# A change to a kernel

A Trainium2 kernel in raw Bass. Each change is traced through the code before it is run; then its result is given, and at the end why.

## The inputs

From the reference program:

~~~python
kernel_name = 'mk_xattn_ffn_d4_seqx_r8_8e31cc'
~~~

The reference program's inputs, by name, type and shape:

~~~text
x: float32 [32, 128, 128]
ctx_2048: float32 [32, 128, 256]
itok_Bx1_68_817: int32 [32, 1]
mask_BxS2_if0: int32 [32, 128]
mask_BxS2_ik0: int32 [32, 128]
mask_BxS2_fk1: float32 [32, 128]
L0_xattn_b: float32 [128]
L0_ffn_w1: float32 [8, 128, 512]
L0_ffn_w2: float32 [8, 512, 128]
L1_xattn_W_in: float32 [128, 128]
L1_xattn_b_in: float32 [128]
L1_xattn_g_res: float32 [128]
L1_xattn_g_init: float32 [256]
L1_ffn_attention_mask: float32 [4, 1, 512, 512]
L1_ffn_position_ids: int32 [4, 512]
L1_ffn_router_w: float32 [128, 1]
L1_ffn_router_b: float32 [1]
L1_ffn_wq: float32 [128, 128]
L1_ffn_wk: float32 [128, 128]
L1_ffn_wv: float32 [128, 128]
L1_ffn_wo: float32 [128, 128]
L1_ffn_w1: float32 [128, 512]
L1_ffn_w2: float32 [512, 128]
L1_ffn_ln1: float32 [128]
L1_ffn_ln2: float32 [128]
L2_xattn_b: float32 [1]
L2_ffn_w1: float32 [512, 128]
L2_ffn_conv_w: float32 [512, 1, 3]
L2_ffn_conv_b: float32 [512]
L2_ffn_w2: float32 [128, 512]
L3_xattn_W_src: float32 [256, 256]
L3_xattn_b_src: float32 [256]
L3_xattn_W_tgt: float32 [128, 128]
L3_xattn_b_tgt: float32 [128]
L3_xattn_W_out: float32 [128, 256]
L3_xattn_b_out: float32 [128]
L3_ffn_norm1_w: float32 [128]
L3_ffn_norm2_w: float32 [128]
L3_ffn_Wq: float32 [128, 128]
L3_ffn_Wdkv: float32 [64, 128]
L3_ffn_Wuk: float32 [128, 64]
L3_ffn_Wuv: float32 [128, 64]
L3_ffn_Wo: float32 [128, 128]
L3_ffn_ln_g: float32 [64]
L3_ffn_ln_b: float32 [64]
L3_ffn_gate_w: float32 [4, 128]
L3_ffn_gate_b: float32 [4]
L3_ffn_W1: float32 [4, 512, 128]
L3_ffn_b1: float32 [4, 512]
L3_ffn_W2: float32 [4, 128, 512]
L3_ffn_b2: float32 [4, 128]
~~~

## The kernel

This version passes the check below. Parts that the changes do not touch are left out, as marked.

~~~python
import itertools
from contextlib import ExitStack
import numpy as np
import concourse.bass as bass
from concourse import mybir
F32 = mybir.dt.float32
BF16 = mybir.dt.bfloat16
I32 = mybir.dt.int32
ALU = mybir.AluOpType
ACT = mybir.ActivationFunctionType
AX = mybir.AxisListType
B, S, D = 32, 128, 128
C = 2 * D
# ... lines 14 to 28 left out
def steps(engine, count, work):
    last = max(lag for lag, _ in work)
    def step(items):
        for lag, stage in work:
            if lag in items:
                stage(*items[lag])
    whole_steps(engine, count, last, step)
# ... lines 36 to 38 left out
def wait_reuse(engine, signal, item, depth, per_item=1):
    if isinstance(item, int) and item < depth:
        return
    semaphore, begun = signal
    engine.wait_ge(semaphore, item * per_item + (begun - (depth - 1) * per_item))
class Link:
    def __init__(self, engine, signal, item, per_item):
        self.engine, self.per_item, self.n = engine, per_item, 0
        self.sem, begun = signal
# ... lines 48 to 71 left out
class Seq:
    def __init__(self, engine, signal, counts):
        self.engine, self.sem, self.counts = engine, signal, counts
# ... lines 75 to 77 left out
    def count(self, instruction):
        self.counts[self.sem] = self.counts.get(self.sem, 0) + 1
# ... lines 80 to 83 left out
def build(nc, t_in, out):
    with ExitStack() as ctx_:
        sems = {}
        def sem(name):
            if name not in sems:
                sems[name] = ctx_.enter_context(nc.semaphore(name))
            return sems[name]
        begun = {}
        def after(name, n=0):
            return sem(name), n + begun.get(name, 0)
# ... lines 94 to 96 left out
        ctx_all = sb("ctx_all", [S, B, C])
        q_all = sb("q_all", [S, B, D])
        kv_all = sb("kv_all", [S, B, C])
        ident = sb("ident", [128, 128])
# ... lines 101 to 112 left out
        ps = ctx_.enter_context(nc.psum_tensor("ps", [128, 8, 512], F32))
# ... lines 114 to 123 left out
        probs = sb("probs", [128, 2, 16 * 128])
# ... lines 125 to 149 left out
        def moments_vector(dve, kind, stats=None, n=B, beside=None):
            c = moments_taken["v"] = moments_taken.get("v", 0) + 1
# ... lines 152 to 163 left out
            if beside == "ctx":
# ... lines 165 to 182 left out
        def table_for(act, function):
            act.wait_ge(sem("ones_set"), 1)
            at = moments_taken["table"] = moments_taken.get("table", -1) + 1
            nc.scalar.activation(table_junk[:, at:at + 1], ones[:, 0:1], function)
        def moments_scalar(act, n=B):
            c = moments_taken["s"] = moments_taken.get("s", 0) + 1
# ... lines 189 to 191 left out
        def norm(dst, b, k=None):
            return nc.vector.tensor_scalar(dst, x_all[:, b, :], mean_all[:, bass.ts(b, 1)], inv_all[:, bass.ts(b, 1)],
# ... lines 194 to 244 left out
        def done(engine, name, item, count, each=1):
# ... lines 246 to 250 left out
        def attention_vector(dve, L, count, heads, normalise, post):
# ... lines 252 to 324 left out
            def add_post(b, k):
                dve.wait_ge(*after("last_turned" if L in LOW else "first_turned", b + 8))
                stream = {"L1": x1_tiles, "L3": x_all, "L4": z_all}[L]
                dst = stream[:, b, :]
                nc.vector.tensor_tensor(dst, dst, product_at(L), ALU.add).then_inc(sem("x_updated"), 1)
# ... lines 330 to 363 left out
        def attention_gpsimd(pool, L, count, heads, raw):
# ... lines 365 to 387 left out
            def copy_v(b, k):
                src = ctx_all[:, b, D:C] if raw else kv_all[:, b, D:C]
# ... lines 390 to 396 left out
            def cut(b, k, u):
                part = probs[:, k % 2, 8 * u * 128:8 * (u + 1) * 128].rearrange("p (h q) -> p h q", h=8)
# ... lines 399 to 409 left out
            steps(pool, count, work)
        def attention_scalar(act, L, count, heads, raw, post):
# ... lines 412 to 432 left out
            def exps(b, k, u):
                done(act, "weighted", b - 2, count)
                bias = bias_col[:, BIASES.index(L), bass.ts(b, 1)] if L in BIASES else 0.0
                if final_jobs(L) == 1:
                    act.wait_ge(*after("scores", b * 2 + 2))
                    pair = 2 * final_pair(b)
                    nc.scalar.activation(probs[:, k % 2, 0:4 * N].rearrange("p (a n) -> p a n", a=2),
                                         ps[:, pair:pair + 2, 0:2 * N], ACT.Exp, bias=bias).then_inc(sem("probs_ready"), 1)
                    return
                if final_jobs(L) == 4:
                    for g in (2 * u, 2 * u + 1):
                        act.wait_ge(*after("scores", b * 4 + (g + 2) % 4 + 1))
                        nc.scalar.activation(probs[:, k % 2, N * g:N * (g + 1)], ps[:, final_bank(L, b, g), 0:N],
# ... lines 446 to 448 left out
                nc.scalar.activation(probs[:, k % 2, 2 * N * u:2 * N * (u + 1)].rearrange("p (a n) -> p a n", a=2),
# ... lines 450 to 454 left out
            def square(b, k):
# ... lines 456 to 458 left out
                nc.scalar.activation(q_all[:, 16 + 2 * (b % 8):18 + 2 * (b % 8), :].rearrange("p a d -> p (a d)"),
                                     ctx_all[:, b, :], ACT.Square, accum_out=ctx_sq[:, b:b + 1]
# ... lines 461 to 480 left out
        def attention_tensor(pe, L, count, heads, mask_parts, mask, post_w):
# ... lines 482 to 486 left out
            def key_rows(b):
                return ctx_all[:, b, 0:D] if raw else qk_tiles[:, b, 128:256] if L == "L1" else kv_all[:, b, 0:D]
# ... lines 489 to 507 left out
            def halves(r_item, s_item, u):
# ... lines 509 to 535 left out
                if r_item is not None:
# ... lines 537 to 557 left out
                    for i in range(per):
                        for g in r_groups:
                            bank, at = raw_at(L, b, g, N)
                            dst = ps[:, bank, at + 128 * i:at + 128 * i + 128]
                            last = nc.tensor.matmul(dst, qTm[rows_of(g), k, 128 * i:128 * i + 128], kT[rows_of(g), k, :],
# ... lines 563 to 565 left out
                if s_item is not None:
                    b, k = s_item
                    for i in range(per):
                        for g in s_groups:
                            bank, at = final_at(L, b, g, N)
                            dst = ps[:, bank, at + 128 * i:at + 128 * i + 128]
                            last = nc.tensor.matmul(dst, sel_max[rows_of(g), i, :], nmT[rows_of(g), k, :], start=False,
# ... lines 573 to 604 left out
            def turns(items):
# ... lines 606 to 629 left out
                def first_part():
# ... lines 631 to 641 left out
                    if post and item(7):
                        b, k = item(7)
                        done(pe, "o_scaled", b, count)
                        last = nc.tensor.transpose(ps[:, 6, 256:384], o_sb[:, k % 2, :], ident[:])
                    if item(1):
# ... lines 647 to 651 left out
                        nc.tensor.transpose(ps[:, 6, 0:128], query_rows(b, k), ident[:])
                        last = nc.tensor.transpose(ps[:, 6, 128:256], key_rows(b), ident[:])
# ... lines 654 to 683 left out
            def weighted(b, k):
# ... lines 685 to 692 left out
                for half in (1, 0):
# ... lines 694 to 698 left out
                    for i in range(deep):
                        for j in range(4):
                            h = half * G + deep * j + i
                            last = nc.tensor.matmul(ps[32 * j:32 * j + 32, 7, 128 * half:128 * half + 128],
                                                    v_tile(k % 2, heads, 4 * half + j, i),
                                                    probs[:, k % 2, 128 * h:128 * h + 128], start=i == 0,
                                                    stop=i == deep - 1)
                last.then_inc(sem("weighted"), 1)
            def step(items):
                second = 5 if BANKS[L] == "items" else 4
                if 2 in items or second in items:
                    halves(items.get(2), items.get(second), 0)
# ... lines 711 to 714 left out
                if 2 in items or 4 in items:
                    halves(items.get(2), items.get(4), 1)
# ... lines 717 to 743 left out
        route_tmp = probs[:, 0, 0:512].rearrange("p (k d) -> p k d", k=RING)
        route_row = probs[0:B, 1, 0:640]
# ... lines 746 to 760 left out
        mg = probs[:, 1, 1536:2048].rearrange("p (t s) -> p t s", t=TILES)
# ... lines 762 to 776 left out
        w_src = sb("w_src", [128, 2, 256])
# ... lines 778 to 793 left out
        z_all = ctx_all[:, 16:32, :].rearrange("p a b -> p (a b)").rearrange("p (b d) -> p b d", b=B)
        inv_ln = ctx_inv
        phase_no = {}
        def phase_end(engine):
            n = phase_no.get(engine, 0) + 1
            phase_no[engine] = n
            engine.drain().then_inc(sem("phase_done"), 1)
            engine.wait_ge(sem("phase_done"), 5 * n)
        def turn_rows(pe):
            def stage(b, k):
                pe.wait_ge(*after("normed", b + 1))
                wait_reuse(pe, after("rowT"), b, 2)
                nc.tensor.transpose(ps[:, k % 2, 0:128], row32[:, k % 2, :], ident[:]).then_inc(sem("turned"), 1)
            return stage
        def turn_x(pe):
            def stage(b, k):
                wait_reuse(pe, after("rowT"), b, 2)
                nc.tensor.transpose(ps[:, k % 2, 0:128], x_all[:, b, :], ident[:]).then_inc(sem("turned"), 1)
            return stage
        def take_rows(act, scale=1.0, dst=None):
            def stage(b, k):
                act.wait_ge(*after("turned", b + 1))
                wait_reuse(act, after("used"), b, 2)
                to = rowT[:, k % 2, :] if dst is None else dst(k)
                nc.scalar.activation(to, ps[:, k % 2, 0:128], ACT.Copy, scale=scale).then_inc(sem("rowT"), 1)
            return stage
# ... lines 820 to 834 left out
        def ffn0_vector(dve):
# ... lines 836 to 839 left out
            steps(dve, B, [(3, add), (4, lambda b, k: measure(dve, after("added"), b))])
# ... lines 841 to 843 left out
        def ffn0_scalar(act):
# ... lines 845 to 850 left out
            steps(act, B, [(1, take_rows(act))])
        def ffn0_tensor(pe):
# ... lines 853 to 862 left out
            steps(pe, B, [(1, turn_x(pe)), (2, multiply)])
# ... lines 864 to 902 left out
        def depool_scalar(act):
# ... lines 904 to 912 left out
            def norm_b(b, k):
# ... lines 914 to 922 left out
            steps(act, B, [(0, spread_lens), (3, norm_b), (4, take_matrix), (4, take_row)])
        def depool_gpsimd(pool):
            def take_patch(b, k):
                wait_reuse(pool, after("used"), b, 2)
                nc.gpsimd.tensor_tensor(patch[:, k % 2, :], ctx_all[:, b, 0:D], g_init[:],
                                        ALU.mult).then_inc(sem("dp_patch"), 1)
            steps(pool, B, [(3, take_patch)])
        def depool_tensor(pe):
# ... lines 931 to 945 left out
            def total(b, k):
# ... lines 947 to 950 left out
                dst = ps[:, 2 + k % 2, 0:128]
                nc.tensor.matmul(dst, rowT[:, k % 2, :], wg[:], start=True, stop=False)
                nc.tensor.matmul(dst, onesb[0:3, :], bias_rows[:, 0:128], start=False, stop=False)
                nc.tensor.matmul(dst, spread[:, k % 2, :], patch[:, k % 2, :], start=False,
                                 stop=True).then_inc(sem("used"), 1)
            def turn(b, k):
                pe.wait_ge(*after("normed", b + 1))
                wait_reuse(pe, after("rowT"), b, 1)
                nc.tensor.transpose(ps[:, 0, 0:128], row32[:, k % 2, :], ident[:]).then_inc(sem("turned"), 1)
            steps(pe, B, [(0, ends), (2, counts), (4, matrix), (4, turn), (5, total)])
        xd_all = q_all
        def route_vector(dve):
# ... lines 963 to 987 left out
            steps(dve, B, [(0, weigh)])
# ... lines 989 to 1008 left out
        def route_scalar(act):
            act.wait_ge(sem("rt_shift"), 1)
            def norm_b(b, k):
                nc.scalar.activation(xd_all[:, b, :], x_all[:, b, :], ACT.Identity, bias=shift_all[:, bass.ts(b, 1)],
                                     scale=inv_all[:, bass.ts(b, 1)]).then_inc(sem("rt_normed"), 1)
            steps(act, B, [(0, norm_b)])
            act.wait_ge(sem("ga_angles"), 1)
            nc.scalar.activation(small[:, 64:96], small[:, 0:32], ACT.Sin).then_inc(sem("ga_sines"), 1)
        def route_tensor(pe):
            pe.wait_ge(sem("rt_wcol"), 1)
            nc.tensor.matmul(ps[0:B, 4, 0:128], wcol[:], ident[:], start=True, stop=True).then_inc(sem("rt_wT"), 1)
            pe.wait_ge(sem("rt_coded"), 1)
            nc.tensor.matmul(ps[:, 5, 0:B], route_row[:, 384:512], ident[0:B, 0:B], start=True, stop=True)
            nc.tensor.matmul(ps[:, 5, B:2 * B], route_row[:, 512:640], ident[0:B, 0:B], start=True,
                             stop=True).then_inc(sem("rt_turned"), 1)
        qD, kvD = q_all, kv_all
        def gather_tensor(pe):
# ... lines 1026 to 1055 left out
            for T in range(TILES):
                last = nc.tensor.transpose(ps[:, 6, 128 * T:128 * T + 128], x1_rows[:, T, :], ident[:])
# ... lines 1058 to 1075 left out
        def gather_vector(dve):
# ... lines 1077 to 1110 left out
            m = probs[:, 0, 0:512].rearrange("p (t s) -> p t s", t=TILES)
# ... lines 1112 to 1118 left out
            for T in range(TILES):
# ... lines 1120 to 1124 left out
                a, c_, d, e = (probs[:, 1, 512 * (T % 2) + 128 * i:512 * (T % 2) + 128 * i + 128].rearrange(
# ... lines 1126 to 1137 left out
        hidden = probs[:, 0, :].rearrange("p (c t) -> p c t", c=4)
        pairT = probs[:, 1, 0:1024].rearrange("p (o t) -> p o t", o=2)
        def expand_tensor(pe):
            for o in range(2):
                for T in range(TILES):
                    pairs = pick_pair[:, o, 4 * T:4 * T + 4, :].rearrange("p h n -> p (h n)")
                    last = nc.tensor.transpose(ps[:, 4 + o, 128 * T:128 * T + 128], pairs, ident[:])
            last.then_inc(sem("ex_pickT"), 1)
            pe.wait_ge(sem("ex_normed"), 1)
            for T in range(TILES):
                last = nc.tensor.transpose(ps[:, 6, 128 * T:128 * T + 128], x1_rows[:, T, :], ident[:])
# ... lines 1149 to 1199 left out
                dve.wait_ge(sem("ex_scattered"), T + 1)
                part = x_all[:, T * PER_TILE:(T + 1) * PER_TILE, :].rearrange("p (j o) d -> p j (o d)", o=2)
                V.tensor_tensor(part, part, ps[:, 4 * (T % 2):4 * (T % 2) + 4, 0:256], ALU.add).then_inc(sem("ex_added"), 1)
                if T:
                    measure_tile(T - 1)
            measure_tile(TILES - 1)
        def bit_vector(dve):
            def norm_b(b, k):
                wait_reuse(dve, after("turned"), b, 2)
                link = Link(dve, after("link"), b, 6)
                m, r = mv[:, k % 2, :], row32[:, k % 2, :]
                yield link.count(norm(r, b))
                yield link.count(nc.vector.tensor_reduce(m[:, 3:4], r, AX.X, ALU.max, apply_absolute_value=True))
                yield link.count(nc.vector.tensor_scalar(m[:, 3:4], m[:, 3:4], 1e-5, 1.0 / 127.0, ALU.max, ALU.mult))
                yield link.count(nc.vector.reciprocal(m[:, 4:5], m[:, 3:4]))
                yield link.count(nc.vector.tensor_scalar(r, r, m[:, 4:5], MAGIC, ALU.mult, ALU.add))
                yield link.count(nc.vector.tensor_scalar(r, r, MAGIC, m[:, 3:4], ALU.subtract, ALU.mult))
                dve.sem_inc(sem("normed"), 1)
                link.end()
            def quantise(b, k):
                dve.wait_ge(sem("bt_silu"), b + 1)
                link = Link(dve, after("link2"), b, 5)
                h, r = probs[:, k % 2, 0:512], rank[:, k % 2, :]
                yield link.count(nc.vector.tensor_reduce(r[:, 0:1], h, AX.X, ALU.max, apply_absolute_value=True))
                yield link.count(nc.vector.tensor_scalar(r[:, 0:1], r[:, 0:1], 1e-5, 1.0 / 127.0, ALU.max, ALU.mult))
                yield link.count(nc.vector.reciprocal(r[:, 1:2], r[:, 0:1]))
                yield link.count(nc.vector.tensor_tensor(scale2[:, k:k + 1], r[:, 0:1], inv_w[:, 3:4], ALU.mult))
                yield link.count(nc.vector.tensor_scalar(h, h, r[:, 1:2], MAGIC, ALU.mult, ALU.add))
                wait_reuse(dve, after("bt_turned2"), b, 2)
                nc.vector.tensor_scalar(q2[:, k % 2, :], h, MAGIC, None, ALU.subtract).then_inc(sem("bt_quantised"), 1)
                link.end()
            def add(b, k):
                dve.wait_ge(sem("bt_out"), b + 1)
                nc.vector.scalar_tensor_tensor(x_all[:, b, :], ps[:, 6 + k % 2, 0:128], scale2[:, k:k + 1],
                                               x_all[:, b, :], ALU.mult, ALU.add).then_inc(sem("added"), 1)
                measure(dve, after("added"), b)
            def take2(b, k):
                dve.wait_ge(sem("bt_turned2"), b + 1)
                wait_reuse(dve, after("bt_out"), b, 2)
                nc.vector.tensor_copy(q2T[:, k % 2, :, :].rearrange("p c t -> p (c t)"),
                                      bank_b[4 + k % 2][:, 0:512]).then_inc(sem("bt_q2T"), 1)
            def step(items):
                in_turns(*([quantise(*items[3])] if 3 in items else []), *([norm_b(*items[0])] if 0 in items else []))
                if 4 in items:
                    take2(*items[4])
                if 5 in items:
                    add(*items[5])
            whole_steps(dve, B, 5, step)
        def bit_scalar(act):
            def silu(b, k):
                act.wait_ge(*after("used", b + 1))
                wait_reuse(act, after("bt_quantised"), b, 2)
                nc.scalar.activation(probs[:, k % 2, 0:512], ps[:, 2 + k % 2, :], ACT.Silu).then_inc(sem("bt_silu"), 1)
            table_for(act, ACT.Silu)
            steps(act, B, [(1, take_rows(act, dst=lambda k: xqT[:, k % 2, 1:129])), (2, silu)])
        def bit_tensor(pe):
            def hidden(b, k):
                pe.wait_ge(*after("rowT", b + 1))
                wait_reuse(pe, after("bt_silu"), b, 2)
                dst = ps[:, 2 + k % 2, :]
                nc.tensor.matmul(dst, onesb[0:3, :], bias_rows[:, 640:1152], start=True, stop=False)
                for tap in range(3):
                    last = nc.tensor.matmul(dst, xqT[:, k % 2, tap:tap + 128], tap_w[:, tap, :],
                                            start=False, stop=tap == 2)
                last.then_inc(sem("used"), 1)
            def turn2(b, k):
                pe.wait_ge(sem("bt_quantised"), b + 1)
                wait_reuse(pe, after("bt_q2T"), b, 2)
                for c in range(4):
                    last = nc.tensor.transpose(bank_b[4 + k % 2][:, 128 * c:128 * c + 128],
                                               q2[:, k % 2, 128 * c:128 * c + 128], identb[:])
                last.then_inc(sem("bt_turned2"), 1)
            def output(b, k):
                pe.wait_ge(sem("bt_q2T"), b + 1)
                wait_reuse(pe, after("added"), b, 2)
                for c in range(4):
                    last = nc.tensor.matmul(ps[:, 6 + k % 2, 0:128], q2T[:, k % 2, c, :], w2_q[:, c, :],
# ... lines 1277 to 1295 stand in the diff
                nc.scalar.activation(q_all[:, b, :], ps[:, 4 + k % 2, 0:128], ACT.Copy,
                                     scale=mask_q[:, bass.ts(b, 1)]).then_inc(sem("cr_q"), 1)
            def take_kv(b, k):
# ... lines 1299 to 1312 stand in the diff
                dst = ps[:, 4 + k % 2, 0:256]
# ... lines 1314 to 1328 stand in the diff
        pair_halves = probs[:, 0, :].rearrange("p (k i n) -> p k i n", k=RING, i=2)
        turned_halves = probs[:, 0, 0:1024].rearrange("p (k n) -> p k n", k=RING)
        PAIRS = B // 2
        def pair_banks(p):
            at = 2 + 2 * (p % 3)
            return ps[:, at:at + 2, :]
        def latent_vector(dve):
            V = nc.vector
            inv_both = inv_all[:, 0:B]
            V.scalar_tensor_tensor(shift_all[:], mean_all[:], -1.0, inv_ln[:], ALU.mult, ALU.mult
                                   ).then_inc(sem("la_shift"), 1)
            def query(b, k):
                dve.wait_ge(*after("used", b + 1))
                wait_reuse(dve, after("la_q"), b, RING)
                src, own = ps[:, 2 + k, :], inv_both[:, b:b + 1]
                half = turned_halves[:, k, :]
                V.scalar_tensor_tensor(half[:, 0:128], src[:, 0:128], own, rope[:, 0, :], ALU.mult, ALU.mult)
                V.scalar_tensor_tensor(half[:, 128:256], src[:, 128:256], own, rope[:, 1, :], ALU.mult, ALU.mult)
                V.bn_stats(lat_stat[:, b, :], src[:, 256:320]).then_inc(sem("la_halves"), 1)
            steps(dve, B, [(3, query)])
            dve.wait_ge(sem("la_halves"), B)
            c = moments_taken["v"] = moments_taken.get("v", 0) + 1
            q = Seq(dve, sem("vector_step"), moments_taken)
            part, var, root, twice, apart = (moment[:, i, 0:B] for i in range(5))
            st = lat_stat
            q.count(V.tensor_tensor(apart, st[:, :, 1], st[:, :, 4], ALU.subtract))
            q.count(V.tensor_tensor(part, st[:, :, 2], st[:, :, 5], ALU.add))
            q(V.tensor_tensor(twice, st[:, :, 1], st[:, :, 4], ALU.add))
            q.count(V.scalar_tensor_tensor(apart, apart, 0.25, apart, ALU.mult, ALU.mult))
            q(V.tensor_tensor(var, inv_both, inv_both, ALU.mult))
            q(V.scalar_tensor_tensor(part, part, 1.0 / LATENT, apart, ALU.mult, ALU.add))
            q(V.tensor_tensor(var, var, part, ALU.mult))
            q(V.tensor_scalar(var, var, 1e-5, None, ALU.add))
            dve.sem_inc(sem("variance"), 1)
            dve.wait_ge(sem("deviation"), c)
            q(V.reciprocal(apart, root))
            q(V.scalar_tensor_tensor(part, apart, -0.5, apart, ALU.mult, ALU.mult))
            q(V.tensor_tensor(part, part, var, ALU.mult))
            q(V.scalar_tensor_tensor(apart, part, 1.5, apart, ALU.add, ALU.mult))
            q(V.tensor_tensor(lat_scale, apart, inv_both, ALU.mult))
            q(V.scalar_tensor_tensor(lat_shift, twice, -0.5, lat_scale, ALU.mult, ALU.mult))
            dve.sem_inc(sem("la_scaled"), 1)
            def key(p, k):
                dve.wait_ge(sem("la_kv"), 2 * p + 2)
                wait_reuse(dve, after("la_k"), p, RING)
                wide = rope[:, 2:4, :].rearrange("p r n -> p (r n)").unsqueeze(1).broadcast_to([128, 2, 256])
                V.tensor_tensor(pair_halves[:, k, :, :], pair_banks(p)[:, :, 0:256], wide, ALU.mult
                                ).then_inc(sem("la_key_halves"), 1)
            dve.wait_ge(sem("la_q"), B)
            steps(dve, PAIRS, [(3, key)])
        def latent_gpsimd(pool):
            pads_gpsimd(pool, 16)
            def query(b, k):
                pool.wait_ge(sem("la_halves"), b + 1)
                half = turned_halves[:, k, :]
                nc.gpsimd.tensor_tensor(q_all[:, b, :], half[:, 0:128], half[:, 128:256],
                                        ALU.add).then_inc(sem("la_q"), 1)
            def key(p, k):
                pool.wait_ge(sem("la_key_halves"), p + 1)
                half = pair_halves[:, k, :, :]
                nc.gpsimd.tensor_tensor(kv_all[:, 2 * p:2 * p + 2, 0:128], half[:, :, 0:128], half[:, :, 128:256],
                                        ALU.add).then_inc(sem("la_k"), 1)
            steps(pool, B, [(4, query)])
            steps(pool, PAIRS, [(4, key)])
        def latent_scalar(act):
            nc.scalar.activation(w_h1[:], w_h1[:], ACT.Copy, scale=col("norm1")).then_inc(sem("la_weights"), 1)
            act.wait_ge(sem("la_centred"), 1)
            nc.scalar.activation(w_h1[:], ps[:, 6, 0:320], ACT.Copy).then_inc(sem("la_weights"), 1)
            act.wait_ge(sem("la_shift"), 1)
            def take_latent(b, k):
                act.wait_ge(sem("la_halves"), b + 1)
                nc.scalar.activation(lat_raw[:, b, :], ps[:, 2 + k, 256:320], ACT.Copy).then_inc(sem("la_raw"), 1)
            def take_z(b, k):
                nc.scalar.activation(z_all[:, b, :], x_all[:, b, :], ACT.Identity, bias=shift_all[:, b:b + 1],
                                     scale=inv_ln[:, b:b + 1]).then_inc(sem("z_set"), 1)
            steps(act, B, [(1, take_rows(act)), (3, take_z), (4, take_latent)])
            moments_scalar(act)
            act.wait_ge(sem("la_scaled"), 1)
# ... lines 1407 to 1423 left out
            steps(act, PAIRS, [(0, scale), (1, take_turned), (3, take_v)])
        def latent_tensor(pe):
            pe.wait_ge(sem("la_weights"), 1)
            nc.tensor.matmul(ps[:, 6, 0:320], centre[:], w_h1[:], start=True, stop=True).then_inc(sem("la_centred"), 1)
            def queries(b, k):
# ... lines 1429 to 1434 left out
            steps(pe, B, [(1, turn_x(pe)), (2, queries)])
            pe.wait_ge(sem("la_raw"), B)
            def turn_latents(p, k):
                pe.wait_ge(sem("la_latent"), 2 * p + 2)
                wait_reuse(pe, after("la_latentT"), p, 2)
                nc.tensor.transpose(ps[:, k % 2, 0:128], o_sb[:, k % 2, :], ident[:]).then_inc(sem("la_latent_turned"), 1)
            def keys(p, k):
# ... lines 1442 to 1447 left out
            steps(pe, PAIRS, [(1, turn_latents), (2, keys)])
        GROUPS = B // 4
        CHUNKS = N_EXP3 * HID // 128
        w_up = ctx_all[:, 0:8, :].rearrange("p a b -> p (a b)").rearrange("p (c h) -> p c h", c=16)
        w_down = ctx_all[:, 8:16, :].rearrange("p a b -> p (a b)").rearrange("p (c h) -> p c h", c=16)
# ... lines 1453 to 1469 left out
        def expert_vector(dve):
# ... lines 1471 to 1502 left out
            def combine(i, k, link, e):
# ... lines 1504 to 1506 left out
                dst = total if e == 0 else term
                link(nc.vector.scalar_tensor_tensor(dst, ps[:, 4 + e % 2, :], b2_col[:, e:e + 1], chosen[:, k, e, :],
# ... lines 1509 to 1559 left out
        def expert_tensor(pe):
            def prepare(i, k):
                pe.wait_ge(sem("mo_normed"), i * 4 + 4)
                for j in range(4):
                    last = nc.tensor.transpose(ps[:, 2, 128 * j:128 * j + 128], xm_rows[:, 128 * j:128 * j + 128],
                                               ident[:])
# ... lines 1566 to 1590 left out
            def turn_back(i):
                pe.wait_ge(sem("mo_total"), i + 1)
                for j in range(4):
                    last = nc.tensor.transpose(ps[:, 7, 128 * j:128 * j + 128], total[:, 128 * j:128 * j + 128],
                                               ident[:])
# ... lines 1596 to 1631 left out
        first_loads = [
            (ident[:], t_in["c_ident"]), (sel_rows[:], t_in["c_sel_rows"]), (iota_p[:], t_in["c_iota_p"]),
            (lens_i[:, 0, :], t_in["itok"].rearrange("b one -> (one b)").partition_broadcast(128)),
# ... lines 1635 to 1637 left out
        loads = [
# ... lines 1639 to 1654 left out
            (w_src[:], t_in["W_srcT"].rearrange("(c f) o -> f c o", f=128)),
# ... lines 1656 to 1674 left out
        def prep_sync(sp):
            n = B // X_PARTS
            for i in range(X_PARTS):
                sp.dma_start(x_all[:, i * n:(i + 1) * n, :], t_in["x"][i * n:(i + 1) * n].rearrange("b s d -> s b d")
                             ).then_inc(sem("x_loaded_%d" % i), 16)
            n = B // CTX_PARTS
            for i in range(CTX_PARTS):
                sp.dma_start(ctx_all[:, i * n:(i + 1) * n, :],
                             t_in["ctx"][i * n:(i + 1) * n].rearrange("b s d -> s b d")
                             ).then_inc(sem("ctx_loaded_%d" % i), 16)
        def late_loads(sp):
            sp.dma_start(kv_all[:, :, 0:128], t_in["f0_w1T"].rearrange("e (c n) h -> n (e c) h", n=128)
                         ).then_inc(sem("l0_weights"), 16)
            sp.dma_start(kv_all[:, :, 128:256], t_in["f0_w2"].rearrange("e (c n) h -> n (e c) h", n=128)
                         ).then_inc(sem("l0_weights"), 16)
            for dst, src in loads:
                sp.dma_start(dst, src, allow_slow_non_contiguous=True).then_inc(sem("small_loaded"), 16)
            sp.wait_ge(sem("l0_weights"), 32)
            sp.wait_ge(sem("small_loaded"), 16 * len(loads))
# ... lines 1694 to 1697 left out
        def prep_scalar(act):
            for dst, src in first_loads:
                act.dma_start(dst, src, allow_slow_non_contiguous=True).then_inc(sem("first_loaded"), 16)
            act.wait_ge(sem("first_loaded"), 16 * len(first_loads))
            A = nc.scalar
            A.activation(identb[:], ident[:], ACT.Copy).then_inc(sem("prep_cast"), 1)
# ... lines 1704 to 1723 left out
        def prep_vector(dve):
# ... lines 1725 to 1732 left out
            q.count(V.tensor_scalar(centre[:], ident[:], 1.0 / D, None, ALU.subtract))
# ... lines 1734 to 1739 left out
                stats(i)
            dve.wait_ge(sem("measured"), B)
        def split_biases(pool):
            q = Seq(pool, sem("aside_seq"), moments_taken)
            pool.wait_ge(sem("small_loaded"), 16 * len(loads))
            for part in range(3):
                q(nc.gpsimd.tensor_copy(bias_parts[:, part, :], bias_cols[:]))
                if part < 2:
                    q(nc.gpsimd.tensor_tensor(bias_cols[:], bias_cols[:], bias_parts[:, part, :], ALU.subtract))
            pool.sem_inc(sem("biases_split"), 1)
        def ffn0_aside(pool):
            q = Seq(pool, sem("aside_seq"), moments_taken)
            V = nc.gpsimd
            q(V.tensor_copy(ik_f[:], lens_i[:, 1, :]))
            pool.sem_inc(sem("valid_ready"), 1)
            q.count(V.tensor_copy(lens_f[:], lens_i[:, 2, :]))
            q.count(V.tensor_copy(pos_f[:], lens_i[:, 3, 0:4]))
            q.count(V.tensor_copy(upperb[:], upper[:]))
            q.count(V.tensor_copy(onesb[:], ones[:]))
            q.count(V.tensor_scalar(wg[:], wg[:], col("g_res"), None, ALU.mult))
            q(V.tensor_scalar(g_init[:], g_init[:], PATCH_GAIN, None, ALU.mult))
        def route_aside(pool):
            q = Seq(pool, sem("aside_seq"), moments_taken)
            V = nc.gpsimd
            bias, valid = small[:, 128:160], small[:, 160:192]
            q.count(V.memset(xqT[:], 0.0))
            q.count(V.tensor_scalar(causal[:], above[:], BIG, None, ALU.mult))
            q(V.tensor_copy(valid, ik_f[:]))
            to_bias(q, V, bias, valid, 1, 1e30, col("L2_b"), any_valid)
            q(V.tensor_scalar(valid, mask_f[:], 0.0, -1.0, ALU.is_equal, ALU.mult))
            q(V.tensor_scalar(valid, valid, 1.0, None, ALU.add))
            to_bias(q, V, bias, valid, 2, 1e30, None, None)
            q(V.tensor_scalar(mask_q[:], mask_f[:], 0.25, None, ALU.mult))
        def round_weights(pool):
            q = Seq(pool, sem("aside_seq"), moments_taken)
            V = nc.gpsimd
            for w, i in ((w1_nat, 0), (w2_nat, 1)):
                q(V.tensor_scalar(w, w, inv_w[:, i:i + 1], MAGIC, ALU.mult, ALU.add))
                q(V.tensor_scalar(w, w, MAGIC, -1.0, ALU.subtract, ALU.max))
            q(V.tensor_scalar(w1_nat, w1_nat, 1.0, inv_w[:, 2:3], ALU.min, ALU.mult))
            q(V.tensor_scalar(w2_q[:].rearrange("p c d -> p (c d)"), w2_nat, 1.0, None, ALU.min))
            for tap in range(3):
                q(V.tensor_tensor(tap_w[:, tap, :], w1_nat, tap_w[:, tap, :], ALU.mult))
        setups = {}
        def pads_gpsimd(pool, heads):
            n = setups["g"] = setups.get("g", 0) + 1
            nc.gpsimd.memset(v_wide[:], 0.0).then_inc(sem("v_cleared"), 1)
            pool.wait_ge(sem("v_cleared"), 3 * n - 2)
            for i in range(2):
                nc.gpsimd.memset(v_blocks(i, heads)[:, :, D // heads:D // heads + 1], 1.0).then_inc(sem("v_cleared"), 1)
            pool.wait_ge(sem("v_cleared"), 3 * n)
        def expert_loads(sp):
            sp.dma_start(w_up.rearrange("p (e c) h -> p e (c h)", e=N_EXP3), t_in["W1T"].rearrange("e d n -> d e n")).then_inc(sem("experts_loaded"), 16)
            sp.dma_start(w_down, t_in["W2T"].rearrange("e (c h) d -> h (e c) d", h=128)).then_inc(sem("experts_loaded"), 16)
            sp.wait_ge(sem("experts_loaded"), 32)
        def store(sp):
            for i in range(GROUPS):
                sp.wait_ge(sem("mo_done"), i + 1)
                sp.dma_start(out[4 * i:4 * i + 4].rearrange("b s d -> s b d"),
                             x_all[:, 4 * i:4 * i + 4, :]).then_inc(sem("stored"), 16)
            sp.wait_ge(sem("stored"), 16 * GROUPS)
        def tile_mask(k, part):
            return mask3[:, k, part, :]
        def causal_mask(g, j):
            return causal[32 * g:32 * g + 32, j, :]
        def clear_choice(dve):
            nc.vector.memset(nm3[:], 0.0).then_inc(sem("choice_cleared"), 1)
            dve.wait_ge(sem("choice_cleared"), 1)
        def row_counts(**more):
            return {n: B * each for n, each in dict(normed=1, turned=1, rowT=1, used=1, **more).items()}
        phases = [
            dict(sync=prep_sync, scalar=prep_scalar, gpsimd=prep_gpsimd, vector=prep_vector),
            dict(vector=lambda e: attention_vector(e, "L0", B, 16, True, False),
                 counts=attention_counts("L0", B, 16, False),
                 gpsimd=lambda e: attention_gpsimd(e, "L0", B, 16, True),
                 scalar=lambda e: attention_scalar(e, "L0", B, 16, True, False),
                 tensor=lambda e: attention_tensor(e, "L0", B, 16, 0, None, None), sync=late_loads),
            dict(vector=ffn0_vector, scalar=ffn0_scalar, tensor=ffn0_tensor, gpsimd=ffn0_aside,
# ... lines 1818 to 1824 stand in the diff
                 gpsimd=lambda e: (attention_gpsimd(e, "L1", TILES, 16, False), round_weights(e)),
                 scalar=lambda e: attention_scalar(e, "L1", TILES, 16, False, True),
                 tensor=lambda e: attention_tensor(e, "L1", TILES, 16, 3, tile_mask, w_o1[:])),
            dict(vector=expand_vector, scalar=expand_scalar, tensor=expand_tensor, gpsimd=lambda e: pads_gpsimd(e, 8)),
            dict(vector=lambda e: attention_vector(e, "L2", B, 8, True, False),
                 counts=attention_counts("L2", B, 8, False),
                 gpsimd=lambda e: attention_gpsimd(e, "L2", B, 8, True),
                 scalar=lambda e: attention_scalar(e, "L2", B, 8, True, False),
                 tensor=lambda e: attention_tensor(e, "L2", B, 8, 0, None, None)),
            dict(vector=bit_vector, scalar=bit_scalar, tensor=bit_tensor,
                 counts=row_counts(added=1, link=6, link2=5)),
            dict(vector=cross_vector, scalar=cross_scalar, tensor=cross_tensor,
                 counts=row_counts(added=1)),
            dict(vector=lambda e: attention_vector(e, "L3", B, 8, False, True),
                 counts=attention_counts("L3", B, 8, True),
                 gpsimd=lambda e: attention_gpsimd(e, "L3", B, 8, False),
                 scalar=lambda e: attention_scalar(e, "L3", B, 8, False, True),
                 tensor=lambda e: attention_tensor(e, "L3", B, 8, 0, None, w_out2[:])),
            dict(vector=lambda e: latent_vector(e), tensor=latent_tensor,
                 scalar=latent_scalar, gpsimd=latent_gpsimd,
                 counts={n: B for n in ("turned", "rowT", "used")}),
            dict(vector=lambda e: attention_vector(e, "L4", B, 16, False, True),
                 counts=attention_counts("L4", B, 16, True),
                 gpsimd=lambda e: attention_gpsimd(e, "L4", B, 16, False),
                 scalar=lambda e: attention_scalar(e, "L4", B, 16, False, True),
                 tensor=lambda e: attention_tensor(e, "L4", B, 16, 1, causal_mask, w_o3[:]),
                 sync=expert_loads),
            dict(vector=lambda e: (clear_choice(e), expert_vector(e)), scalar=expert_scalar, tensor=expert_tensor, gpsimd=expert_gpsimd,
                 sync=store),
        ]
        def with_moments(kind, phase, beside=None):
            v, a, wide = phase["vector"], phase["scalar"], B if beside is None else 2 * B
            return dict(phase, vector=lambda e: (moments_vector(e, kind, beside=beside), v(e)),
                        scalar=lambda e: (moments_scalar(e, wide), a(e)))
        for at, kind, beside in ((1, "ln", None), (2, "ln", None), (3, "ln_rms", "ctx"), (4, "ln", None),
                                 (8, "ln", None), (9, "ln", None), (10, "ln", None), (12, "ln_rms6", "ln"),
                                 (14, "rms", None)):
            phases[at] = with_moments(kind, phases[at], beside)
        def run(engine, name):
            begun.clear()
            for phase in phases:
                if name in phase:
                    phase[name](engine)
                phase_end(engine)
                for n, count in phase.get("counts", {}).items():
                    begun[n] = begun.get(n, 0) + count
        block = ctx_.enter_context(nc.Block())
        @block.sync
        def _(sp):
            run(sp, "sync")
        @block.scalar
        def _(act):
            run(act, "scalar")
        @block.gpsimd
        def _(pool):
            run(pool, "gpsimd")
        @block.vector
        def _(dve):
            run(dve, "vector")
        @block.tensor
        def _(pe):
            run(pe, "tensor")
def constants():
    t = np.arange(128)
    a = np.exp(np.float64(np.log(-np.expm1(-0.001))))
    power = t[:, None] - t[None, :]
    f32 = np.float32
    inv = 1.0 / 10000.0 ** (np.arange(4) / 4)
    ang = np.arange(S)[:, None].astype(f32) * inv.astype(f32)[None, :]
    cos, sin = np.cos(ang.astype(np.float64)), np.sin(ang.astype(np.float64))
    cos_q = np.tile(np.concatenate([cos, cos], 1), (1, 16))
    sin_q = np.tile(np.concatenate([-sin, sin], 1), (1, 16))
    s = 8 ** -0.5
    slot = np.arange(128) % SLOTS
    batch = np.arange(128) // SLOTS
    up, none = np.arange(1, SLOTS + 1), np.full(SLOTS, -1)
    sel = np.zeros((128, 16))
    for i in range(16):
        sel[3 * i:3 * i + 3, i] = sel[64 + 3 * i:64 + 3 * i + 3, i] = 1
    row = t % 32
    sel_rows = np.stack([row // 2 == i for i in range(4)] + [(row >= 8) & (row < 11)], 1)
    hmask = np.stack([row // 8 == i for i in range(4)] + [row // 16 == i for i in range(2)], 1)
    pv_pick = np.zeros((128, 2, 72))
    for j in range(4):
        for n in range(18):
            pv_pick[32 * j + n, 0, 18 * j + n] = 1
        for n in range(17):
            pv_pick[32 * j + n, 1, 17 * j + n] = 1
    return {
        "c_pv_pick": pv_pick.astype(f32),
        "c_ident": np.eye(128, dtype=f32),
        "c_upper": (t[:, None] <= t[None, :]).astype(f32),
        "c_above": (t[None, None, :] > 32 * np.arange(4)[None, :, None] + t[:, None, None] % 32).astype(f32),
        "c_toep": np.where(power >= 0, a ** np.maximum(power, 0), 0).astype(f32),
        "c_iota_p": np.stack([t, t + 1, t - 127], 1).astype(f32),
        "c_iota_pair": np.tile(np.concatenate([up, none, none, up]), (128, 1)).astype(f32),
        "c_sel": sel.astype(f32),
        "c_sel_rows": sel_rows.astype(f32),
        "c_hmask": hmask.astype(f32),
        "c_rope": np.stack([cos_q, sin_q, cos_q * s, sin_q * s], 1).astype(f32),
        "c_outside": np.where((batch[:, None] == batch[None, :]) & (slot[None, :] < KEPT), 0, BIG).astype(f32),
        "c_own": (batch[:, None] == np.arange(PER_TILE)[None, :]).astype(f32),
        "c_freq": np.tile(inv.astype(f32), (128, 1)),
        "c_first": np.tile(np.arange(N_EXP3, 0, -1), (128, 1)).astype(f32),
    }
def kernel(**inputs):
    import concourse.bacc as bacc
    from concourse.bass_utils import run_bass_kernel_spmd
    get = {k: np.asarray(v) for k, v in inputs.items()}
    T = lambda a, *p: np.ascontiguousarray(np.transpose(a, p or None))
# ... lines 1935 to 1941 stand in the diff
        "g_init": get["L1_xattn_g_init"], "amask": get["L1_ffn_attention_mask"],
        "posT": T(get["L1_ffn_position_ids"]), "router_w": get["L1_ffn_router_w"],
        "router_b": get["L1_ffn_router_b"], "wq": get["L1_ffn_wq"], "wk": get["L1_ffn_wk"],
        "wv": get["L1_ffn_wv"], "wo": get["L1_ffn_wo"], "w1": get["L1_ffn_w1"], "w2": get["L1_ffn_w2"],
        "ln1": get["L1_ffn_ln1"], "ln2": get["L1_ffn_ln2"], "L2_b": get["L2_xattn_b"],
        "b_w1T": T(get["L2_ffn_w1"]), "conv_wT": T(get["L2_ffn_conv_w"][:, 0, :]), "conv_b": get["L2_ffn_conv_b"],
        "b_w2T": T(get["L2_ffn_w2"]), "W_srcT": T(get["L3_xattn_W_src"]), "b_src": get["L3_xattn_b_src"],
        "W_tgtT": T(get["L3_xattn_W_tgt"]), "b_tgt": get["L3_xattn_b_tgt"], "W_outT": T(get["L3_xattn_W_out"]),
        "b_out": get["L3_xattn_b_out"], "norm1": get["L3_ffn_norm1_w"], "norm2": get["L3_ffn_norm2_w"],
        "WqT": wqT, "WqT_turned": np.ascontiguousarray(wqT[:, turned]), "WdkvT": T(get["L3_ffn_Wdkv"]),
        "WukT": wukT, "WukT_turned": np.ascontiguousarray(wukT[:, turned]), "WuvT": T(get["L3_ffn_Wuv"]),
        "WoT": T(get["L3_ffn_Wo"]), "ln_g": get["L3_ffn_ln_g"], "ln_b": get["L3_ffn_ln_b"],
        "gateT": T(get["L3_ffn_gate_w"]), "gate_b": get["L3_ffn_gate_b"],
        "W1T": T(get["L3_ffn_W1"], 0, 2, 1), "W2T": T(get["L3_ffn_W2"], 0, 2, 1),
        "b1T": T(get["L3_ffn_b1"].reshape(16, 128)), "b2T": T(get["L3_ffn_b2"]),
    }
    arrays.update(constants())
    nc = bacc.Bacc("TRN2", target_bir_lowering=False, num_devices=1)
    t_in = {n: nc.dram_tensor("in_" + n, a.shape, mybir.dt.from_np(a.dtype), kind="ExternalInput").ap()
            for n, a in arrays.items()}
    out = nc.dram_tensor("out_0", (B, S, D), F32, kind="ExternalOutput").ap()
    build(nc, t_in, out)
    got = run_bass_kernel_spmd(nc, [{"in_" + n: a for n, a in arrays.items()}], core_ids=[0])
    return got.results[0]["out_0"]
~~~

## The check

Each version is built for the chip and then run in the instruction-level simulator with its race detector on. The run must end, and the outputs must be finite and agree with the reference within bounds. A version can fail by a data race, a semaphore race, a deadlock, NaN or inf, wrong values, a read of memory that it has not written, or a refusal by the build. The simulator fills memory that was never written with NaN and refuses most reads of bytes that still belong to an earlier tile. The race detector takes semaphore waits and drains, with what follows from them, as order. Queue order serves between TensorE's matmuls and transposes, except in the row-tile case below; on another engine it does not order a compute instruction's write after an earlier compute instruction's read, whatever the distance. It also counts as data races, when nothing orders them, two engines on one PSUM bank and 32-partition quadrant, reads included; two matmuls from different row tiles of one tiling mode into one bank and quadrant; and two Pool instructions in which different Q7 cores both read or both write the same 16 partitions, the cores being counted from each operand's start partition. A wait on an engine's compute instruction covers its earlier compute instructions. Most reads of SBUF or PSUM bytes last written under another tensor's name are refused, padding included.

## Change 1, to the kernel above

~~~diff
--- before.py
+++ after.py
@@ -1277,19 +1277,19 @@
                                             start=c == 0, stop=c == 3)
                 last.then_inc(sem("bt_out"), 1)
             steps(pe, B, [(4, turn2), (5, output), (1, turn_rows(pe)), (2, hidden)])
+        ctxT = ctx_all[:].rearrange("p a b -> p (a b)").rearrange("p (c b s) -> p c b s", c=2, b=B)
+        def context_by_feature(sp):
+            for c in range(2):
+                sp.dma_start(ctxT[:, c, :, :], t_in["ctxT"][128 * c:128 * c + 128]).then_inc(sem("ctxT_loaded"), 16)
         def cross_vector(dve):
             def norm_b(b, k):
                 wait_reuse(dve, after("turned"), b, 2)
                 norm(row32[:, k % 2, :], b).then_inc(sem("normed"), 1)
-            def take_ctx(b, k):
-                dve.wait_ge(sem("cr_ctx_turned"), b + 1)
-                wait_reuse(dve, after("cr_kv"), b, 2)
-                nc.vector.tensor_copy(probs[:, k % 2, 0:256], ps[:, 2 + k % 2, 0:256]).then_inc(sem("cr_ctxT"), 1)
             def add(b, k):
                 dve.wait_ge(*after("used", b + 1))
                 nc.vector.tensor_tensor(x_all[:, b, :], x_all[:, b, :], ps[:, 4 + k % 2, 128:256],
                                         ALU.add).then_inc(sem("added"), 1)
-            steps(dve, B, [(0, norm_b), (1, take_ctx), (3, add)])
+            steps(dve, B, [(0, norm_b), (3, add)])
         def cross_scalar(act):
             def take_q(b, k):
                 act.wait_ge(*after("added", b + 1))
@@ -1299,14 +1299,8 @@
                 act.wait_ge(sem("cr_kv"), b + 1)
                 nc.scalar.activation(kv_all[:, b, :], ps[:, 6 + k % 2, 0:256], ACT.Copy,
                                      scale=mask_f[:, bass.ts(b, 1)]).then_inc(sem("cr_kv_taken"), 1)
-            steps(act, B, [(1, take_rows(act)), (3, take_kv), (3, take_q)])
+            steps(act, B, [(1, take_rows(act)), (2, take_kv), (3, take_q)])
         def cross_tensor(pe):
-            def turn_ctx(b, k):
-                wait_reuse(pe, after("cr_ctxT"), b, 2)
-                for c in range(2):
-                    last = nc.tensor.transpose(ps[:, 2 + k % 2, 128 * c:128 * c + 128],
-                                               ctx_all[:, b, 128 * c:128 * c + 128], ident[:])
-                last.then_inc(sem("cr_ctx_turned"), 1)
             def queries(b, k):
                 pe.wait_ge(*after("rowT", b + 1))
                 wait_reuse(pe, after("cr_q"), b, 2)
@@ -1314,15 +1308,16 @@
                 nc.tensor.matmul(dst, onesb[0:3, :], bias_rows[:, 384:640], start=True, stop=False)
                 nc.tensor.matmul(dst, rowT[:, k % 2, :], w_tgt[:], start=False, stop=True).then_inc(sem("used"), 1)
             def keys(b, k):
-                pe.wait_ge(sem("cr_ctxT"), b + 1)
+                if b == 0:
+                    pe.wait_ge(sem("ctxT_loaded"), 32)
                 wait_reuse(pe, after("cr_kv_taken"), b, 2)
                 dst = ps[:, 6 + k % 2, 0:256]
                 nc.tensor.matmul(dst, onesb[0:3, :], bias_rows[:, 128:384], start=True, stop=False)
                 for c in range(2):
-                    last = nc.tensor.matmul(dst, probs[:, k % 2, 128 * c:128 * c + 128], w_src[:, c, :],
+                    last = nc.tensor.matmul(dst, ctxT[:, c, b, :], w_src[:, c, :],
                                             start=False, stop=c == 1)
                 last.then_inc(sem("cr_kv"), 1)
-            steps(pe, B, [(1, turn_rows(pe)), (1, turn_ctx), (2, queries), (2, keys)])
+            steps(pe, B, [(1, turn_rows(pe)), (1, keys), (2, queries)])
         lat_raw = ctx_all[:, 0:8, :].rearrange("p a b -> p (a b)").rearrange("p (b n) -> p b n", b=B)
         lat_stat = ctx_all[:, 8, 0:6 * B].rearrange("p (b n) -> p b n", b=B)
         lat_scale, lat_shift = ctx_all[:, 9, 0:B], ctx_all[:, 9, B:2 * B]
@@ -1818,7 +1813,8 @@
                  counts={n: B for n in ("turned", "rowT", "used", "added")}),
             dict(vector=depool_vector, scalar=depool_scalar, tensor=depool_tensor, gpsimd=depool_gpsimd,
                  counts=row_counts(added=1, link2=2, link3=1)),
-            dict(vector=route_vector, scalar=route_scalar, tensor=route_tensor, gpsimd=route_aside),
+            dict(vector=route_vector, scalar=route_scalar, tensor=route_tensor, gpsimd=route_aside,
+                 sync=context_by_feature),
             dict(vector=gather_vector, scalar=gather_scalar, tensor=gather_tensor),
             dict(vector=lambda e: attention_vector(e, "L1", TILES, 16, False, True),
                  counts=attention_counts("L1", TILES, 16, True),
@@ -1935,7 +1931,7 @@
     turned = np.arange(128).reshape(16, 2, 4)[:, ::-1, :].reshape(-1)
     wqT, wukT = T(get["L3_ffn_Wq"]), T(get["L3_ffn_Wuk"])
     arrays = {
-        "x": get["x"], "ctx": get["ctx_2048"], "itok": get["itok_Bx1_68_817"],
+        "x": get["x"], "ctx": get["ctx_2048"], "ctxT": T(get["ctx_2048"], 2, 0, 1), "itok": get["itok_Bx1_68_817"],
         "if0T": T(get["mask_BxS2_if0"]), "ik0T": T(get["mask_BxS2_ik0"]), "fk1T": T(get["mask_BxS2_fk1"]),
         "L0_b": get["L0_xattn_b"], "f0_w1T": T(get["L0_ffn_w1"], 0, 2, 1), "f0_w2": get["L0_ffn_w2"],
         "w_inT": T(get["L1_xattn_W_in"]), "b_in": get["L1_xattn_b_in"], "g_res": get["L1_xattn_g_res"],
~~~

### Trace

1. Hunks in order.
 - Cross phase, view and load: adds `ctxT`, a view of `ctx_all` as [128, 2, 32, 128], and `context_by_feature`, two DMAs into it on the sync queue, semaphore `ctxT_loaded` +16 each.
 - `cross_vector`: removes `take_ctx` (PSUM banks 2 and 3 into `probs`; semaphores `cr_ctx_turned`, `cr_kv`, `cr_ctxT`).
 - `cross_scalar`: `take_kv` moves from lag 3 to lag 2.
 - `cross_tensor`: removes `turn_ctx`; `keys` waits for `ctxT_loaded` at b == 0, reads `ctxT[:, c, b, :]` and runs at lag 1.
 - Phase list: entry 4 (route) gains `sync=context_by_feature`.
 - Host: new array `ctxT`, the transpose (2, 0, 1) of the context.

2. Shapes. `ctx_all` is [S, B, C], so each partition holds 32 × 256 = 8192 fp32 values, and 2 × 32 × 128 = 8192. The host array is [256, 32, 128]; slice `128 * c:128 * c + 128` is [128, 32, 128], which matches `ctxT[:, c, :, :]`. The destination runs 4096 contiguous elements per partition and steps partitions only in dim 0. The DMA goes from DRAM to SBUF on the sync queue with no cast, so it is legal there.

3. The new matmul operand. `ctxT[:, c, b, :]` is [128 features, 128 positions], stationary, with `w_src[:, c, :]` as [128, 256] moving. The product is [positions, 256], which is what the old transposed copy gave. Both operands are fp32 in SBUF and the output takes 256 fp32 of a bank. This is right provided the bytes hold `ctxT` in phase 10.

4. Does the new lag deadlock the cross phase? `keys` at b = 0 waits for `ctxT_loaded` 32, reached by two increments of 16 issued in phase 4. At b = 2, `wait_reuse(pe, after("cr_kv_taken"), b, 2)` asks for one `take_kv`. In step 3 the PE runs `keys(2)`, needing `take_kv(0)`, which the scalar queue runs in step 2. Ahead of it there lies `take_rows` of item 1, which needs `turned` from PE step 2. That turn precedes `keys(2)`. At b = 16 it needs 15 and at b = 31 it needs 30, with the same distance. No cycle arises from the printed waits.

5. Waits that left with the removed blocks. `cr_ctxT` ordered the transposed copy before `keys`, and `cr_kv` guarded the reuse of `probs`. Both buffers have gone from this phase. `cr_kv` is still counted and `take_kv` still waits for `b + 1`. Banks 2 and 3 are no longer used by the printed stages; banks 6 and 7 alternate under `cr_kv` and `cr_kv_taken`.

6. Who reads `ctx_all` before the new DMA writes it? Phase 3 reads it in `take_patch` (`ctx_all[:, b, 0:D]`). That phase ends with `phase_end`: each engine drains, increments `phase_done` and waits for 5 × n. The sync engine takes part too, so at phase 4 it has waited for 20 from phases 0 to 3. The DMA is therefore ordered after those reads. Whether the left-out lines of route touch `ctx_all` in phase 4 cannot be told.

7. Who reads `ctx_all` after the DMA and before cross? Counting the list: 0 prep, 1 L0, 2 ffn0, 3 depool, 4 route, 5 gather, 6 L1, 7 expand, 8 L2, 9 bit, 10 cross. Phase 8 has `gpsimd=lambda e: attention_gpsimd(e, "L2", B, 8, True)`, whose fifth argument is `raw`. In it, `copy_v` takes `src = ctx_all[:, b, D:C] if raw else kv_all[:, b, D:C]`. So L2 reads `ctx_all` for b = 0, 16, 31 alike. `key_rows` on the PE also has `ctx_all[:, b, 0:D] if raw`; the line that sets `raw` there is left out, but the GPSIMD read is certain.

8. Are those reads ordered after the DMA's completion? `context_by_feature` issues two DMAs and returns with no wait. Then `phase_end` does `engine.drain().then_inc(sem("phase_done"), 1)` on the sync engine. The Trainium skill says the ordering a kernel has for a DMA is its completion semaphore, whose full count says the data has landed; the drain speaks for the engine, while the transfer runs on separate SDMA engines. Some of the kernel's other loads agree: `late_loads` waits for `l0_weights` 32 and `small_loaded`, and `expert_loads` waits for `experts_loaded` 32, both before `phase_end`.

9. Does any other wait close it? `ctxT_loaded` is waited for in one printed place, `if b == 0: pe.wait_ge(sem("ctxT_loaded"), 32)` in `keys`, in phase 10 on the PE. Phase 8 comes two phases earlier. The left-out lines of `attention_gpsimd` are part of the unchanged kernel and cannot name a semaphore that this change introduces. So the write of `ctx_all` by the DMA and the read by `copy_v` in phase 8 have nothing between them that orders them. The real distance in time may be long, but the detector goes by order, not by time.

10. What would the reads yield even with the transfer landed? L2 item b takes elements 256b + 128 to 256b + 255 of each partition. In the original layout that is position p, batch b, features 128 to 255. In the new one, for b = 0, it is feature p of batch 1 over positions 0 to 127; for b = 16 it is feature 128 + p of batch 1; for b = 31, feature 128 + p of batch 31. L2's values would be the wrong numbers, all finite, so a wrong result stands behind the race.

11. The later reuse of `ctx_all`: `lat_raw`, `lat_stat`, `lat_scale`, `lat_shift` and `z_all` are written in phase 12, and `w_up` and `w_down` in phase 13. The PE has waited for 32 in phase 10 and the phase barriers carry that order on, so these writes are covered. The remaining parts close.

12. Weighing. Two faults come from one cause: the context is overwritten in route while L2 still needs it. The missing order between the sync DMAs and the L2 reads holds on every schedule and is met in phase 8, while the wrong numbers appear only when outputs are compared. If a drain of the sync engine were counted as covering its DMAs, the wrong values would come first instead. The forecast is a data race on `ctx_all`.

Verdict before the run: it fails with a data race (chance of passing: 2 in 100).

### Result

The version failed with a data race.

~~~text
RaceCondition: Single-core race (core 0)
READ(ctx_all) without proper synchronization with prior op WRITE(ctx_all) that updates ctxT_loaded to 16, but this READ only waited on ctxT_loaded >= 0. The prior op is SDMA packets on HWDGE queue of SP (qSPDynamicHW) engines 0,1,2,3,4,5,6,7,8,9,10,11,12,13,14,15 (#70 on engine 0).
Prior Instruction I-133 :  SP DMACopy wait:S[phase_done]>=20 out=[dt.float32@ctx_all_set:[[8192, 128], [1, 4096]]] in=[dt.float32@in_ctxT_set:[[4096, 128], [1, 4096]]] queue=qSPDynamicHW mode=Copy oob_is_err=True cce_op=AluOpType.bypass single_packet=False ant_dge_precooked=True  update:S[ctxT_loaded]+=16
Current Instruction I-15449 :  PE Matmult out=[dt.float32@ps_set+3200:[[4096, 128], [1, 128]]] in=[dt.float32@ident_set:[[128, 128], [1, 128]], dt.float32@ctx_all_set:[[8192, 128], [1, 128]]] start_tensor_calc=True stop_tensor_calc=True is_transpose=True tile_size=(128, 128) tile_position=(0, 0) 
~~~

## Trying a fix

Steps 7 to 9 found this. I-15449 transposes `ctx_all` elements 0 to 127 into `ps` 3200 = 6 × 512 + 128, `key_rows(0)` in L2; I-133 is the `ctxT` load after `phase_done` 20. The load must start after phase 8's barrier, which also mends step 10's wrong values.

~~~diff
--- before.py
+++ after.py
@@ -1814,6 +1814,5 @@
             dict(vector=depool_vector, scalar=depool_scalar, tensor=depool_tensor, gpsimd=depool_gpsimd,
                  counts=row_counts(added=1, link2=2, link3=1)),
-            dict(vector=route_vector, scalar=route_scalar, tensor=route_tensor, gpsimd=route_aside,
-                 sync=context_by_feature),
+            dict(vector=route_vector, scalar=route_scalar, tensor=route_tensor, gpsimd=route_aside),
             dict(vector=gather_vector, scalar=gather_scalar, tensor=gather_tensor),
             dict(vector=lambda e: attention_vector(e, "L1", TILES, 16, False, True),
@@ -1828,5 +1827,5 @@
                  scalar=lambda e: attention_scalar(e, "L2", B, 8, True, False),
                  tensor=lambda e: attention_tensor(e, "L2", B, 8, 0, None, None)),
-            dict(vector=bit_vector, scalar=bit_scalar, tensor=bit_tensor,
+            dict(vector=bit_vector, scalar=bit_scalar, tensor=bit_tensor, sync=context_by_feature,
                  counts=row_counts(added=1, link=6, link2=5)),
             dict(vector=cross_vector, scalar=cross_scalar, tensor=cross_tensor,
~~~

The load moves to phase 9, behind `phase_done` 45, so L2's reads precede it and see the original context. `keys(0)` still waits for `ctxT_loaded` 32. The earlier kernel read the context intact in phase 10, so nothing before then writes it. Left-out lines of the bit phase could still read it, which is unlikely. Step 4's cross-phase lags and step 3's operands have not yet been run to the end; their counts hold. Chance of passing: 91 in 100.

The patched version passed the check.

The run confirms that moving the load behind phase 8 removes the race, and that step 4's lags and step 3's operands hold; the version was not run on a chip. The patch cures the fault and gives up the load's overlap with phases 4 to 8. Naming `key_rows(0)` rests on a left-out line that sets `raw`. "must start after phase 8's barrier" is too strong: after L2's last read is enough. Phase 10's sync entry would also do.

## Why change 1 failed

The Trainium skill's page on DMA gives the rule: a DMA's data has landed when its completion semaphore has its full count. A drain of the sync engine, which issued this load, does not stand for it. A load into a reused buffer also has to start after the last read of the old contents. Before the change `ctx_all` kept the original context through the cross phase, so L2 needed no wait on such a load. A chip would be harmed: with the transfer landed, L2 would read features where it expects positions.

The trace in hindsight. Steps 7 to 9 decided it and hold. Step 7 rested on `copy_v` and left `key_rows` open; the message names a PE transpose, which fits `key_rows` with `raw` true. Step 12's doubt whether a drain of the sync engine covers its DMAs is settled: it does not. The wrong L2 values of step 10 are not in the patched version, which overwrites the context after L2; by themselves they were not run.

To carry over. When a load into a reused buffer is placed in an early phase, list every later phase that still reads or writes the old contents, whether before or after the wait on the load, and issue the load only after those accesses; a wait on the DMA's own semaphore then orders each read of the new contents behind it, which a drain of the sync engine does not.
